# A change to a kernel

A Trainium2 kernel in raw Bass. Each change is traced through the code before it is run; then its result is given, and at the end why.

## The inputs

From the reference program:

~~~python
kernel_name = 'mk_adaln_d1_jaxref_r8_ed65a6'
_drawn_inputs = setup_inputs
def setup_inputs(seed: int=0):
    np.random.seed(seed)
    _w = jnp.asarray
    def _L0_attn_setup():
        import jax, jax.numpy as jnp
        import numpy as np
        H = 512
        D = H // 4
        key = jax.random.key(seed)
        k1, k2, k3, k4, k5 = jax.random.split(key, 5)
        x = jax.random.normal(k1, (4, 512, H), dtype=jnp.float32)
        s_in = 1.0 / np.sqrt(H)
        Wqkv = jax.random.normal(k2, (H, 3 * D), dtype=jnp.float32) * s_in
        bqkv = jax.random.normal(k3, (3 * D,), dtype=jnp.float32) * 0.01
        Wo = jax.random.normal(k4, (D, H), dtype=jnp.float32) * (1.0 / np.sqrt(D))
        bo = jax.random.normal(k5, (H,), dtype=jnp.float32) * 0.01
        return {'x': x, 'Wqkv': Wqkv, 'bqkv': bqkv, 'Wo': Wo, 'bo': bo}
    _L0_attn_in = _L0_attn_setup()
    def _L0_ffn_setup():
        import jax, jax.numpy as jnp
        import numpy as np
        NUM_EXPERTS = 4
        HIDDEN = 512
        RANK = 8
        ALPHA = 8.0
        SCALE = ALPHA / RANK
        key = jax.random.key(seed)
        ks = jax.random.split(key, 6)
        B, T, H, E, R = (4, 512, HIDDEN, NUM_EXPERTS, RANK)
        x = jax.random.normal(ks[0], (B, T, H), dtype=jnp.float32)
        W_up = jax.random.normal(ks[1], (H, H), dtype=jnp.float32) / np.sqrt(H)
        gate_w = jax.random.normal(ks[2], (E, H), dtype=jnp.float32) / np.sqrt(H)
        expert_bias = jnp.zeros((E,), dtype=jnp.float32)
        lora_A = jax.random.normal(ks[3], (E, R, H), dtype=jnp.float32) / np.sqrt(H)
        lora_B = jax.random.normal(ks[4], (E, H, R), dtype=jnp.float32) * 0.01
        return {'x': x, 'W_up': W_up, 'gate_w': gate_w, 'expert_bias': expert_bias, 'lora_A': lora_A, 'lora_B': lora_B}
    _L0_ffn_in = _L0_ffn_setup()
    _L0_c = _w((lambda *s: np.random.randn(*s).astype(np.float32) * 0.05)(4, 512))
    _L0_wmod = _w((lambda *s: np.random.randn(*s).astype(np.float32) * 0.05)(512, 6 * 512) * 512 ** (-0.5))
    _d = {'L0_attn_x': _L0_attn_in['x'], 'L0_attn_Wqkv': _L0_attn_in['Wqkv'], 'L0_attn_bqkv': _L0_attn_in['bqkv'], 'L0_attn_Wo': _L0_attn_in['Wo'], 'L0_attn_bo': _L0_attn_in['bo'], 'L0_ffn_W_up': _L0_ffn_in['W_up'], 'L0_ffn_gate_w': _L0_ffn_in['gate_w'], 'L0_ffn_expert_bias': _L0_ffn_in['expert_bias'], 'L0_ffn_lora_A': _L0_ffn_in['lora_A'], 'L0_ffn_lora_B': _L0_ffn_in['lora_B'], 'L0_c': _L0_c, 'L0_wmod': _L0_wmod}
    _x0 = _d['L0_attn_x']
    _d['L0_attn_x'] = jax.random.normal(jax.random.fold_in(jax.random.key(seed), 1), (4, 512, 512), dtype=_x0.dtype)
    del _x0
    return _d
def setup_inputs(seed=0):
    import zlib
    import numpy as np
    out = dict(_drawn_inputs(seed))
    spreads = {'L0_ffn_expert_bias': (0.0, 0.8)}
    factors = {'L0_attn_Wqkv': 2.671,
     'L0_attn_bqkv': 8.0,
     'L0_attn_Wo': 2.689,
     'L0_attn_bo': 8.0,
     'L0_ffn_gate_w': 8.0,
     'L0_ffn_lora_A': 8.0,
     'L0_ffn_lora_B': 8.0}
    for name, (base, spread) in spreads.items():
        noise = np.random.default_rng([zlib.crc32(name.encode()), seed]).standard_normal(out[name].shape)
        drawn = base * np.exp(spread * noise) if base else spread * noise
        out[name] = jnp.asarray(drawn.astype(out[name].dtype))
    for name, factor in factors.items():
        out[name] = (out[name] * factor).astype(out[name].dtype)
    return out
~~~

## The kernel

This version passes the check below. Parts that the changes do not touch are left out, as marked.

~~~python
from contextlib import ExitStack
import concourse.bass as bass
from concourse import mybir
ALU = mybir.AluOpType
ACT = mybir.ActivationFunctionType
AX_X = mybir.AxisListType.X
F32 = mybir.dt.float32
F32R = mybir.dt.float32r
P = 128
B = 4
T = 512
H = 512
D = 128
E = 4
R = 8
NT = T // P
NK = H // P
ER = E * R
GZ = E + ER
LAST = B - 1
LN_EPS = 1e-5
SCORE_SCALE = float(D) ** -0.5
GATE_FLOOR = 0.25
SEQ = ("ca", "sa", "ga", "cb", "sb", "gb")
SECTION = {"sa": 0, "ca": 1, "ga": 2, "sb": 3, "cb": 4, "gb": 5}
GATE_STEPS = 4
Z_STEPS = 6
ZROWS = 3 * ER
EQ_AT, FIRST_AT, ZM_AT = 160, 192, 256
def psum_plan():
    order = [
        (5, "cT"), (6, "mod", "ca"), (0, "x1T", 0, 0), (1, "x1T", 0, 1), (2, "x1T", 0, 2), (3, "x1T", 0, 3),
        (4, "qkv", 0, 0), (5, "qkv", 0, 1), (7, "qkv", 0, 2), (0, "mod", "sa"), (1, "qb_row"), (2, "mod", "ga"),
        (3, "qb_col"),
        (6, "S", 0, 0), (0, "S", 0, 1), (1, "S", 0, 2), (3, "S", 0, 3), (4, "V", 0), (5, "gate_row", "ga"),
        (7, "x1T", 1, 0), (2, "x1T", 1, 1), (5, "x1T", 1, 2), (4, "x1T", 1, 3),
# ... lines 37 to 44 left out
    for b in range(1, B):
        last = b == LAST
# ... lines 47 to 51 left out
            order += [(m[kt], "x1T", b + 1, kt) for kt in range(NK)]
        order += [(m[4], "zl", b - 1)] + [(m[t], "PT", b, t) for t in range(NT)] + [(f[1], "F", b - 1, 1)]
        order += [(m[0], "O", b), (m[4], "zT", b - 1), (f[2], "F", b - 1, 2)]
        order += [(m[i], "Y", b, t) for t, i in enumerate((1, 2, 3, 0))] + [(f[0], "F", b - 1, 3)]
        if not last:
            order += [(m[i], "qkv", b + 1, j) for j, i in enumerate((4, 1, 2))]
            order += [(m[3], "x2T", b, 0), (m[0], "x2T", b, 1), (f[1], "x2T", b, 2), (f[2], "x2T", b, 3), (f[0], "gz", b)]
            m, f = (m[3], m[0], m[4], m[1], m[2]), (f[1], f[2], f[0])
        else:
            order += [(m[i], "x2T", b, kt) for kt, i in enumerate((4, 1, 2, 3))] + [(m[0], "gz", b)]
            order += [(f[1], "F", b, 0), (m[4], "zl", b), (f[2], "F", b, 1), (m[4], "zT", b), (f[0], "F", b, 2),
                      (m[1], "F", b, 3)]
    place, earlier, holds = {}, {}, [None] * 8
    for bank, *name in order:
        place[tuple(name)] = bank
        earlier[tuple(name)] = holds[bank]
        holds[bank] = tuple(name)
    return place, earlier
def adaln_block(nc: bass.Bass, x, wqkv, bqkv, wo, bo, wup, gate_w, expert_bias, lora_a, lora_b, c, wmod, out):
    place, earlier = psum_plan()
    with ExitStack() as ctx:
        def sb(name, shape, dt=F32):
            return ctx.enter_context(nc.sbuf_tensor(name, shape, dt))
        def sem(name):
            return ctx.enter_context(nc.semaphore(name))
        bank = [ctx.enter_context(nc.psum_tensor(f"bank{i}", [P, 512], F32)) for i in range(8)]
        ident = sb("ident", [P, P])
# ... lines 79 to 88 left out
        modT = {s: sb(f"modT_{s}", [P, NK, B]) for s in ("ca", "cb")}
# ... lines 90 to 117 left out
        xn2_p = sb("xn2_p", [P, NT, H])
# ... lines 119 to 122 left out
        h2hi = sb("h2hi", [P, NK, T], F32R)
        h2lo = sb("h2lo", [P, NK, T], F32R)
# ... lines 125 to 131 left out
        gz = sb("gz", [2 * GZ, T])
# ... lines 133 to 135 left out
        zT = sb("zT", [P, T], F32R)
# ... lines 137 to 176 left out
        S = {n: sem(n) for n in names}
        def at(*name):
            return bank[place[name]]
        def emptied(kind, *of):
            if kind == "mod":
                return {"ca": ("modT_ready", 1), "sa": ("sa_split_ready", 2), "ga": ("gate_step", 1),
                        "cb": ("modT_ready", 2), "sb": ("sb_split_ready", 2), "gb": ("gate_step", GATE_STEPS + 1)}[of[0]]
            if kind == "gate_row":
                return "gates_ready", ("ga", "gb").index(of[0]) + 1
            b, i = (*of, 0, 0)[:2]
            return {
                "cT": ("silu_step", 4), "gateA": ("gzw_lo_ready", 1), "loraB": ("lb_ready", 1),
                "wupT": ("wup_lo_ready", b + 1), "qb_row": ("qb_row_ready", 1), "qb_col": ("qb_sum_ready", 1),
                "fb": ("fb_rows_ready", 1), "gzb": ("gzb_sum_ready", 1),
                "x1T": ("h1_lo", NK * b + i + 1), "x2T": ("h2_lo", NK * b + i + 1),
                "qkv": ("vT_ready", b + 1) if i == 2 else ("qk_lo_ready", 2 * b + i + 1),
                "V": ("v_lo_ready", b + 1), "S": ("p_ready", NT * b + i + 1), "PT": ("pt_lo", NT * b + i + 1),
                "O": ("o_lo_ready", b + 1), "Y": ("x2_ready", NT * b + i + 1),
                "gz": ("gz_ready", b + 1), "zl": ("zst_ready", 2 * b + 2), "zT": ("zT_ready", b + 1),
                "F": ("f_gb_ready", NT * b + i + 1),
            }[kind]
        silu = silu_tmp[:, 0, :].rearrange("p (k b) -> p k b", k=NK)
        gates_dram = nc.dram_tensor("gates_dram", (2, B, H), F32).ap()
        def xn1_done(engine, b, t=NT):
            if b < 2:
                engine.wait_ge(S["xn1_ready"], NT * b + t)
            else:
                engine.wait_ge(S["xn1_late_ready"], NT * (b - 2) + t)
# ... lines 205 to 210 left out
            def load_first(s):
                for kt in range(NK):
                    sp.dma_start(raw[s][:, kt, :], wmod_v[SECTION[s]][:, kt, :]).then_inc(first_mod_in[s][kt], 16)
            def wait_used(s):
                sp.wait_ge(S["mod_psum"], SEQ.index(s) + 1)
            def write_gate(i):
                sp.wait_ge(S["gates_ready"], i + 1)
                sp.dma_start(gates_dram[i], gates[:, i, :]).then_inc(gates_out, 16)
                sp.wait_ge(gates_out, 16 * (i + 1))
# ... lines 220 to 278 left out
        def _(pe):
            def keep_warm(dst, n):
                for _ in range(n):
                    nc.tensor.matmul(dst[:, 0:P], ident[:], ident[:], start=True, stop=True)
            def open_bank(*name):
                before = earlier[name]
                if before is not None:
                    ready, count = emptied(*before)
                    pe.wait_ge(S[ready], count)
                return at(*name)
            def products(dst, pairs, first=True, last=True):
                total = 3 * len(pairs)
                i = 0
                for (w_hi, w_lo), (m_hi, m_lo) in pairs:
                    for w, m in ((w_hi, m_lo), (w_lo, m_hi), (w_hi, m_hi)):
                        mm = nc.tensor.matmul(dst, w, m, start=first and i == 0, stop=last and i == total - 1)
                        i += 1
                return mm
# ... lines 297 to 313 left out
            def gate_to_rows(s):
                i = ("ga", "gb").index(s)
                dst = open_bank("gate_row", s)
                pe.wait_ge(S["gate_col_ready"], i + 1)
                for kt in range(NK):
                    mm = nc.tensor.transpose(dst[0:B, kt * P:(kt + 1) * P], gate_col[:, i, kt, :], ident[:])
                mm.then_inc(S["gate_row_psum"], 1)
# ... lines 321 to 328 left out
            def qkv_shift_columns():
                dst = open_bank("qb_col")
                pe.wait_ge(S["qb_row_ready"], 1)
                for j in range(3):
                    mm = nc.tensor.transpose(dst[:, j * 2 * B:(j + 1) * 2 * B], qb_row[:, j * D:(j + 1) * D],
                                             ident[0:2 * B, 0:2 * B])
                mm.then_inc(S["qb_col_psum"], 1)
# ... lines 336 to 343 left out
            def x1_transposes(b):
                xn1_done(pe, b)
                for kt in range(NK):
                    dst = open_bank("x1T", b, kt)
                    for t in range(NT):
                        mm = nc.tensor.transpose(dst[:, t * P:(t + 1) * P], xn1[:, t, kt * P:(kt + 1) * P], ident[:])
                    mm.then_inc(S["x1T_psum"], 1)
            def qkv(b, kts):
                for kt in kts:
                    if b == 0:
                        pe.wait_ge(S["wqkv_hi_ready"], kt + 1)
                        pe.wait_ge(S["wqkv_lo_ready"], kt + 1)
                    pe.wait_ge(S["h1_hi"], NK * b + kt + 1)
                    pe.wait_ge(S["h1_lo"], NK * b + kt + 1)
                    for j in range(3):
                        f = slice(j * D, (j + 1) * D)
                        dst = open_bank("qkv", b, j) if kt == 0 else at("qkv", b, j)
                        mm = products(dst[:], [((wqkv_hi[:, kt, f], wqkv_lo[:, kt, f]), (h1hi[:, kt, :], h1lo[:, kt, :]))],
                                      first=kt == 0, last=kt == NK - 1)
                        if kt == NK - 1:
                            mm.then_inc(S["qkv_psum"], 1)
# ... lines 365 to 377 left out
            def v_transposes(b):
                dst = open_bank("V", b)
                pe.wait_ge(S["vT_ready"], b + 1)
                for t in range(NT):
                    mm = nc.tensor.transpose(dst[:, t * D:(t + 1) * D], vT[:, t * P:(t + 1) * P], ident[:])
                mm.then_inc(S["V_psum"], 1)
            def p_transposes(b):
                for t in range(NT):
                    dst = open_bank("PT", b, t)
                    pe.wait_ge(S["p_ready"], NT * b + t + 1)
                    for kt in range(NT):
                        mm = nc.tensor.transpose(dst[:, kt * P:(kt + 1) * P], xn2_p[:, t, kt * P:(kt + 1) * P], ident[:])
                    mm.then_inc(S["PT_psum"], 1)
# ... lines 391 to 405 left out
                    q = slice(t * P, (t + 1) * P)
                    products(dst[:], [((o_hi[:, q], o_lo[:, q]), (wo_hi[:], wo_lo[:]))]).then_inc(S["Y_psum"], 1)
            def x2_transposes(b):
                pe.wait_ge(S["xn2_ready"], NT * (b + 1))
                for kt in range(NK):
                    dst = open_bank("x2T", b, kt)
                    for t in range(NT):
                        mm = nc.tensor.transpose(dst[:, t * P:(t + 1) * P], xn2_p[:, t, kt * P:(kt + 1) * P], ident[:])
                    mm.then_inc(S["x2T_psum"], 1)
            def last_x2_transposes():
                b = LAST
                for t in range(NT):
                    pe.wait_ge(S["xn2_ready"], NT * b + t + 1)
                    for kt in range(NK):
                        dst = open_bank("x2T", b, kt) if t == 0 else at("x2T", b, kt)
                        mm = nc.tensor.transpose(dst[:, t * P:(t + 1) * P], xn2_p[:, t, kt * P:(kt + 1) * P], ident[:])
                        if t == NT - 1:
                            mm.then_inc(S["x2T_psum"], 1)
            def gate_and_lora_a(b):
                dst = open_bank("gz", b)
                if b == 0:
                    pe.wait_ge(S["gzw_hi_ready"], 1)
                    pe.wait_ge(S["gzw_lo_ready"], 1)
                for kt in range(NK):
                    w = gzw[:, kt, :, :].rearrange("p a g -> p (a g)")
                    pe.wait_ge(S["h2_hi"], NK * b + kt + 1)
                    nc.tensor.matmul(dst[0:2 * GZ, :], w, h2hi[:, kt, :], start=kt == 0, stop=False)
                    pe.wait_ge(S["h2_lo"], NK * b + kt + 1)
                    mm = nc.tensor.matmul(dst[0:2 * GZ, :], w, h2lo[:, kt, :], start=False, stop=kt == NK - 1)
                mm.then_inc(S["gz_psum"], 1)
            def z_to_tokens(b):
                dst = open_bank("zl", b)
                if b == 0:
                    pe.wait_ge(S["fold_ready"], 1)
                pe.wait_ge(S["gz_ready"], b + 1)
                for t in range(NT):
                    mm = nc.tensor.matmul(dst[:, t * GZ:(t + 1) * GZ], gz[:, t * P:(t + 1) * P], fold[:],
                                          start=True, stop=True)
                mm.then_inc(S["zl_psum"], 1)
            def z_transposes(b):
                dst = open_bank("zT", b)
                pe.wait_ge(S["zsel_ready"], 2 * b + 1)
                pe.wait_ge(S["zst_ready"], 2 * (b + 1))
                for t in range(NT):
                    mm = nc.tensor.transpose(dst[:, t * P:(t + 1) * P], zst[:, t].bitcast(F32), ident[:])
                mm.then_inc(S["zT_psum"], 1)
            def up(b, t, kts=range(NK)):
                dst = open_bank("F", b, t) if kts[0] == 0 else at("F", b, t)
                if b == 0 and t == 0 and kts[0] == 0:
                    pe.wait_ge(S["wup_hi_ready"], NK)
                    pe.wait_ge(S["wup_lo_ready"], NK)
                q = slice(t * P, (t + 1) * P)
                products(dst[:], [((h2hi[:, kt, q], h2lo[:, kt, q]), (wup_hi[:, kt, :], wup_lo[:, kt, :]))
                                  for kt in kts], first=kts[0] == 0, last=False)
            def lora_up(b, t):
                if b == 0 and t == 0:
                    pe.wait_ge(S["lb_ready"], 1)
                    pe.wait_ge(S["fb_rows_ready"], 1)
                if t == 0:
                    pe.wait_ge(S["zT_ready"], b + 1)
                nc.tensor.matmul(at("F", b, t)[:], zT[:, t * P:(t + 1) * P], lbw[:], start=False,
                                 stop=True).then_inc(S["F_psum"], 1)
            def gate_transposes():
                dst = open_bank("gateA")
# ... lines 470 to 474 left out
            def lora_b_transposes():
# ... lines 476 to 480 left out
                mm.then_inc(S["loraB_psum"], 1)
            def w_up_transposes(kts):
                pe.wait_ge(wup_in, 16)
                for kt in kts:
# ... lines 485 to 547 left out
            for b in range(1, B):
# ... lines 549 to 561 left out
                up(b - 1, 1)
                pv(b)
                z_transposes(b - 1)
                up(b - 1, 2, (0, 1))
                out_projection(b)
                lora_up(b - 1, 0)
                lora_up(b - 1, 1)
                up(b - 1, 2, (2, 3))
                lora_up(b - 1, 2)
                up(b - 1, 3)
                lora_up(b - 1, 3)
                if not last:
                    qkv(b + 1, (0, 1))
                    x2_transposes(b)
                    qkv(b + 1, (2, 3))
                    gate_and_lora_a(b)
            b = LAST
            last_x2_transposes()
            gate_and_lora_a(b)
            up(b, 0)
            z_to_tokens(b)
            up(b, 1)
            z_transposes(b)
            up(b, 2, (0, 1))
            lora_up(b, 0)
            lora_up(b, 1)
            up(b, 2, (2, 3))
            lora_up(b, 2)
            up(b, 3)
            lora_up(b, 3)
        @block.scalar
        def _(act):
            def h1_high(b, kts=range(NK)):
                for kt in kts:
                    act.wait_ge(S["x1T_psum"], NK * b + kt + 1)
                    if b == 0 and kt == 0:
                        act.wait_ge(S["modT_ready"], 1)
                    if b and kt == 0:
                        act.wait_ge(S["qkv_psum"], 3 * b)
                    nc.scalar.activation(h1hi[:, kt, :], at("x1T", b, kt)[:], ACT.Copy,
                                         scale=modT["ca"][:, kt, b:b + 1]).then_inc(S["h1_hi"], 1)
            def gate_rows_evacuate(s):
                i = ("ga", "gb").index(s)
                act.wait_ge(S["gate_row_psum"], i + 1)
                nc.scalar.activation(gates[:, i, :], at("gate_row", s)[0:B, :], ACT.Copy).then_inc(S["gates_ready"], 1)
            def qkv_evacuate(b):
                for j in range(2):
                    act.wait_ge(S["qkv_psum"], 3 * b + j + 1)
                    if b:
                        act.wait_ge(S["S_psum"], NT * b)
                    if b == 0 and j == 0:
                        act.wait_ge(S["qb_ready"], 1)
                    nc.scalar.activation(qk_hi[:, j, :], at("qkv", b, j)[:], ACT.Identity,
                                         bias=qb[:, j, b:b + 1]).then_inc(S["qk_hi_ready"], 1)
                act.wait_ge(S["qkv_psum"], 3 * b + 3)
                if b:
                    act.wait_ge(S["V_psum"], b)
                nc.scalar.activation(vT[:], at("qkv", b, 2)[:], ACT.Identity,
                                     bias=qb[:, 2, b:b + 1]).then_inc(S["vT_ready"], 1)
            def v_evacuate(b):
                act.wait_ge(S["V_psum"], b + 1)
                if b:
                    act.wait_ge(S["O_psum"], b)
                nc.scalar.activation(v_hi[:].rearrange("p t d -> p (t d)"), at("V", b)[:],
                                     ACT.Copy).then_inc(S["v_hi_ready"], 1)
# ... lines 627 to 635 left out
            def pt_high(b, tiles=range(NT)):
                for t in tiles:
# ... lines 638 to 640 left out
                    nc.scalar.activation(phi[:, :, t * P:(t + 1) * P],
                                         at("PT", b, t)[:].rearrange("p (k q) -> p k q", k=NT),
                                         ACT.Copy).then_inc(S["pt_hi"], 1)
            def o_high(b):
                act.wait_ge(S["O_psum"], b + 1)
                if b:
                    act.wait_ge(S["Y_psum"], NT * b)
                nc.scalar.activation(o_hi[:], at("O", b)[:], ACT.Copy).then_inc(S["o_hi_ready"], 1)
            def ln1_normalise(b):
                for t in range(NT):
                    act.wait_ge(S["ln1_shift"], NT * (b - 2) + t + 1)
                    if t == 0:
                        act.wait_ge(S["x1T_psum"], NK * b)
                        if b == 2:
                            act.wait_ge(S["wupT_psum"], NK)
                    nc.scalar.activation(xn1[:, t, :], xs[:, b, t, :], ACT.Identity, bias=shift[:, 0, t:t + 1],
                                         scale=rstd[:, 0, t:t + 1]).then_inc(S["xn1_late_ready"], 1)
            def wqkv_high(kt):
                act.wait_ge(wqkv_in[kt], 16)
                nc.scalar.activation(wqkv_hi[:, kt, :], raw["wqkv"][:, kt, 0:3 * D], ACT.Copy).then_inc(S["wqkv_hi_ready"], 1)
            def ln2_normalise(b, tiles=range(NT)):
                for t in tiles:
                    act.wait_ge(S["ln2_shift"], NT * b + t + 1)
                    if t == 0:
                        act.wait_ge(S["PT_psum"], NT * (b + 1))
                    nc.scalar.activation(xn2_p[:, t, :], xs[:, b, t, :], ACT.Identity, bias=shift[:, 1, t:t + 1],
                                         scale=rstd[:, 1, t:t + 1]).then_inc(S["xn2_ready"], 1)
            def h2_high(b):
                for kt in range(NK):
                    act.wait_ge(S["x2T_psum"], NK * b + kt + 1)
                    if kt == 0:
                        if b:
                            act.wait_ge(S["F_psum"], NT * b)
                        else:
                            act.wait_ge(S["modT_ready"], 2)
                    nc.scalar.activation(h2hi[:, kt, :], at("x2T", b, kt)[:], ACT.Copy,
                                         scale=modT["cb"][:, kt, b:b + 1]).then_inc(S["h2_hi"], 1)
            def wo_high(b):
                act.wait_ge(S["wo_ga_ready"], b + 1)
                if b:
                    act.wait_ge(S["Y_psum"], NT * b)
                nc.scalar.activation(wo_hi[:], wo_ga[:], ACT.Copy).then_inc(S["wo_hi_ready"], 1)
            def gz_evacuate(b):
                act.wait_ge(S["gz_psum"], b + 1)
                if b:
                    act.wait_ge(S["zl_psum"], b)
                else:
                    act.wait_ge(S["gz_bias_ready"], 1)
                nc.scalar.activation(gz[:], at("gz", b)[0:2 * GZ, :], ACT.Identity,
                                     bias=gz_bias[:, b:b + 1]).then_inc(S["gz_ready"], 1)
            def zT_evacuate(b):
                act.wait_ge(S["zT_psum"], b + 1)
                if b:
                    act.wait_ge(S["F_psum"], NT * b)
                nc.scalar.activation(zT[:], at("zT", b)[:], ACT.Copy).then_inc(S["zT_ready"], 1)
            def wup_high(kts):
                for kt in kts:
                    act.wait_ge(S["wupT_psum"], kt + 1)
                    nc.scalar.activation(wup_hi[:, kt, :], at("wupT", kt)[:], ACT.Copy).then_inc(S["wup_hi_ready"], 1)
            act.wait_ge(S["cT_psum"], 1)
            nc.scalar.activation(silu_tmp[:, 0, :], at("cT")[:, 0:NK * B], ACT.Exp, scale=-1.0).then_inc(S["silu_step"], 1)
            wqkv_high(0)
            wqkv_high(1)
# ... lines 704 to 708 left out
            act.wait_ge(S["qb_row_psum"], 1)
            nc.scalar.activation(qb_row[:], at("qb_row")[0:2 * B, 0:3 * D], ACT.Copy).then_inc(S["qb_row_ready"], 1)
            qkv_evacuate(0)
            softmax(0, (0, 1, 2))
# ... lines 713 to 725 left out
            nc.scalar.activation(gzw[:, :, 0, :], at("gateA")[:, 0:NK * GZ].rearrange("p (k g) -> p k g", k=NK),
                                 ACT.Copy).then_inc(S["gzw_hi_ready"], 1)
            act.wait_ge(S["loraB_psum"], 1)
            nc.scalar.activation(lbw[0:ZROWS, :], at("loraB")[0:ZROWS, :], ACT.Copy).then_inc(S["lb_hi_ready"], 1)
            wo_high(1)
            act.wait_ge(S["fb_psum"], 1)
            nc.scalar.activation(fb_hi[ZROWS:P, :].bitcast(F32R), at("fb")[ZROWS:P, :], ACT.Copy).then_inc(S["fb_hi_ready"], 1)
            ln1_normalise(2)
            gz_evacuate(0)
            for b in range(1, B):
# ... lines 736 to 739 left out
                if b == 1:
                    gate_rows_evacuate("gb")
                if not last:
                    h1_high(b + 1)
                pt_high(b)
                o_high(b)
                zT_evacuate(b - 1)
                if b + 2 < B:
                    ln1_normalise(b + 2)
                ln2_normalise(b)
                if not last:
                    wo_high(b + 1)
                h2_high(b)
                if not last:
                    qkv_evacuate(b + 1)
                gz_evacuate(b)
            zT_evacuate(LAST)
        @block.vector
        def _(dve):
            def ln1_stats(b, tiles):
                for t in tiles:
                    if b == 0:
                        dve.wait_ge(x0_in[t], 16)
                    elif t == 0:
                        dve.wait_ge(x_in[b], 16)
# ... lines 765 to 773 left out
            def first_ln1_aggregate(t):
                dve.wait_ge(S["ln1_stats"], t + 1)
                nc.vector.bn_aggr(moments[:, 0, t, :], stats[:, 0, t, :]).then_inc(S["ln1_aggr"], 1)
            def first_ln1_variance(t):
                dve.wait_ge(S["ln1_aggr"], t + 1)
                nc.vector.tensor_scalar(var_eps[:, 0, t:t + 1], moments[:, 0, t, 1:2], LN_EPS, None,
                                        ALU.add).then_inc(S["ln1_var"], 1)
            def first_ln1_normalise(tiles):
                for t in tiles:
                    dve.wait_ge(S["ln1_rstd"], t + 1)
                    nc.vector.tensor_scalar(xn1[:, t, :], xs[:, 0, t, :], moments[:, 0, t, 0:1], rstd[:, 0, t:t + 1],
                                            ALU.subtract, ALU.mult).then_inc(S["xn1_ready"], 1)
            def second_ln1_normalise():
                dve.wait_ge(S["ln1_rstd"], NT + 1)
                dve.wait_ge(S["x1T_psum"], NK)
                for t in range(NT):
                    nc.vector.tensor_scalar(xn1[:, t, :], xs[:, 1, t, :], moments[:, 0, t, 0:1], rstd[:, 0, t:t + 1],
                                            ALU.subtract, ALU.mult).then_inc(S["xn1_ready"], 1)
            def section(s):
                dve.wait_ge(S["mod_psum"], SEQ.index(s) + 1)
                return at("mod", s)[:, 0:NK * B]
            def scale_columns(s):
                nc.vector.tensor_scalar(modT[s][:].rearrange("p k b -> p (k b)"), section(s), 1.0, None,
                                        ALU.add).then_inc(S["modT_ready"], 1)
                dve.wait_ge(S["modT_ready"], 1 + ("ca", "cb").index(s))
            def split_sa():
                total = section("sa").rearrange("p (k b) -> p k b", k=NK)
                nc.vector.tensor_copy(sa_split[:, :, 0, :], total).then_inc(S["sa_split_ready"], 1)
                dve.wait_ge(S["sa_split_ready"], 1)
                nc.vector.tensor_tensor(sa_split[:, :, 1, :], total, sa_split[:, :, 0, :].bitcast(F32),
                                        ALU.subtract).then_inc(S["sa_split_ready"], 1)
# ... lines 805 to 812 left out
            def gate_columns(s):
# ... lines 814 to 828 left out
                nc.vector.scalar_tensor_tensor(gate_col[:, i].rearrange("p k b -> p (k b)"), gate_tmp[:, 1, :], -1.0,
                                               gate_tmp[:, 2, :], ALU.add, ALU.mult).then_inc(S["gate_col_ready"], 1)
            def qkv_shift():
                dve.wait_ge(S["qb_col_psum"], 1)
# ... lines 833 to 846 left out
            def ffn_shift_rows():
                dve.wait_ge(S["fb_hi_ready"], 1)
                dve.wait_ge(S["pool_const"], 3)
                nc.vector.scalar_tensor_tensor(lbw[ZROWS:P, :], fb_hi[ZROWS:P, :], low_rows[ZROWS:P, :],
                                               at("fb")[ZROWS:P, :], ALU.mult, ALU.subtract).then_inc(S["fb_rows_ready"], 1)
            def h1_low(b, kts=range(NK)):
                for kt in kts:
                    dve.wait_ge(S["h1_hi"], NK * b + kt + 1)
                    nc.vector.scalar_tensor_tensor(h1lo[:, kt, :], at("x1T", b, kt)[:], modT["ca"][:, kt, b:b + 1],
                                                   h1hi[:, kt, :].bitcast(F32), ALU.mult,
                                                   ALU.subtract).then_inc(S["h1_lo"], 1)
            def h2_low(b):
                for kt in range(NK):
                    dve.wait_ge(S["h2_hi"], NK * b + kt + 1)
                    nc.vector.scalar_tensor_tensor(h2lo[:, kt, :], at("x2T", b, kt)[:], modT["cb"][:, kt, b:b + 1],
                                                   h2hi[:, kt, :].bitcast(F32), ALU.mult,
                                                   ALU.subtract).then_inc(S["h2_lo"], 1)
            def qk_low(b):
                for j in range(2):
                    dve.wait_ge(S["qk_hi_ready"], 2 * b + j + 1)
                    nc.vector.scalar_tensor_tensor(qk_lo[:, j, :], at("qkv", b, j)[:], qb[:, j, b:b + 1],
                                                   qk_hi[:, j, :].bitcast(F32), ALU.add,
                                                   ALU.subtract).then_inc(S["qk_lo_ready"], 1)
            def v_low(b):
                dve.wait_ge(S["v_hi_ready"], b + 1)
                nc.vector.tensor_tensor(v_lo[:].rearrange("p t d -> p (t d)"), at("V", b)[:],
                                        v_hi[:].bitcast(F32).rearrange("p t d -> p (t d)"),
                                        ALU.subtract).then_inc(S["v_lo_ready"], 1)
            def maxima(b):
                for t in range(NT):
# ... lines 877 to 879 left out
                    nc.vector.tensor_scalar(neg_max[:, t:t + 1], row_max[:, t:t + 1], -SCORE_SCALE, None,
                                            ALU.mult).then_inc(S["negmax_ready"], 1)
            def pt_low(b, tiles=range(NT)):
                for t in tiles:
                    dve.wait_ge(S["pt_hi"], NT * b + t + 1)
                    q = slice(t * P, (t + 1) * P)
                    nc.vector.tensor_tensor(plo[:, :, q], at("PT", b, t)[:].rearrange("p (k q) -> p k q", k=NT),
                                            phi[:, :, q].bitcast(F32), ALU.subtract).then_inc(S["pt_lo"], 1)
            def inverse_sums(b):
                dve.wait_ge(S["p_ready"], NT * (b + 1))
                nc.vector.reciprocal(row_inv[:], row_sum[:]).then_inc(S["inv_ready"], 1)
            def o_low(b):
                dve.wait_ge(S["o_hi_ready"], b + 1)
                nc.vector.tensor_tensor(o_lo[:], at("O", b)[:], o_hi[:].bitcast(F32),
                                        ALU.subtract).then_inc(S["o_lo_ready"], 1)
            def residual(b, t):
                if t == 0:
                    dve.wait_ge(S["inv_ready"], b + 1)
                dve.wait_ge(S["Y_psum"], NT * b + t + 1)
                dve.wait_ge(S["xb_ready"], NT * b + t + 1)
                nc.vector.scalar_tensor_tensor(xs[:, b, t, :], at("Y", b, t)[:], row_inv[:, t:t + 1],
                                               xs[:, b, t, :], ALU.mult, ALU.add).then_inc(S["x2_ready"], 1)
            def ln2_moments(b, t):
                if b and t == 0:
                    dve.wait_ge(S["ln2_shift"], NT * b)
                dve.wait_ge(S["x2_ready"], NT * b + t + 1)
                nc.vector.bn_stats(stats[:, 1, t, :], xs[:, b, t, :]).then_inc(S["ln2_stats"], 1)
                dve.wait_ge(S["ln2_stats"], NT * b + t + 1)
                nc.vector.bn_aggr(moments[:, 1, t, :], stats[:, 1, t, :]).then_inc(S["ln2_aggr"], 1)
                dve.wait_ge(S["ln2_aggr"], NT * b + t + 1)
                nc.vector.tensor_scalar(var_eps[:, 1, t:t + 1], moments[:, 1, t, 1:2], LN_EPS, None,
                                        ALU.add).then_inc(S["ln2_var"], 1)
            def choose_expert(b):
                done = Z_STEPS * b
                zl = at("zl", b)[:, 0:NT * GZ].rearrange("p (t g) -> p t g", t=NT)
                equal = at("zl", b)[:, EQ_AT:EQ_AT + NT * E].rearrange("p (t e) -> p t e", t=NT)
                first = at("zl", b)[:, FIRST_AT:FIRST_AT + NT * E].rearrange("p (t e) -> p t e", t=NT)
                zm = at("zl", b)[:, ZM_AT:ZM_AT + NT * ER].rearrange("p (t z) -> p t z", t=NT)
                dve.wait_ge(S["zl_psum"], b + 1)
                nc.vector.reduce_max(z_max[:, 0, :], zl[:, :, 0:E], AX_X).then_inc(S["z_step"], 1)
                dve.wait_ge(S["z_step"], done + 1)
                nc.vector.tensor_tensor(equal, zl[:, :, 0:E], z_max[:, 0, :].unsqueeze(2).to_broadcast([P, NT, E]),
                                        ALU.is_equal).then_inc(S["z_step"], 1)
                dve.wait_ge(S["z_step"], done + 2)
                nc.vector.tensor_tensor(first, equal, first_wins[:], ALU.mult).then_inc(S["z_step"], 1)
                dve.wait_ge(S["z_step"], done + 3)
                nc.vector.reduce_max(z_max[:, 1, :], first, AX_X).then_inc(S["z_step"], 1)
                dve.wait_ge(S["z_step"], done + 4)
                nc.vector.tensor_tensor(z_arg[:], first, z_max[:, 1, :].unsqueeze(2).to_broadcast([P, NT, E]),
                                        ALU.is_equal).then_inc(S["z_step"], 1)
                dve.wait_ge(S["z_step"], done + 5)
                nc.vector.tensor_tensor(zm.rearrange("p t (e r) -> p t e r", e=E),
                                        zl[:, :, E:GZ].rearrange("p t (e r) -> p t e r", e=E),
                                        z_arg[:].unsqueeze(3).to_broadcast([P, NT, E, R]),
                                        ALU.mult).then_inc(S["z_step"], 1)
                if b:
                    dve.wait_ge(S["zT_psum"], b)
                else:
                    dve.wait_ge(S["pool_const"], 2)
                shifts = zst[:, :, ZROWS:ZROWS + 4 * B].bitcast(F32).rearrange("p t (k b) -> p t k b", k=4)
                nc.vector.memset(shifts[:, :, :, b], -1.0).then_inc(S["zsel_ready"], 1)
                if b:
                    nc.vector.memset(shifts[:, :, :, b - 1], 0.0).then_inc(S["zsel_ready"], 1)
                dve.wait_ge(S["z_step"], done + 6)
                twice = zst[:, :, 0:4 * ER].rearrange("p t (a s z) -> p t a s z", a=2, s=2)[:, :, :, 0, :]
                nc.vector.tensor_copy(twice, zm.unsqueeze(2).to_broadcast([P, NT, 2, ER])).then_inc(S["zst_ready"], 1)
                dve.wait_ge(S["zst_ready"], 2 * b + 1)
                nc.vector.tensor_tensor(zst[:, :, ER:2 * ER], zm, zst[:, :, 0:ER].bitcast(F32),
                                        ALU.subtract).then_inc(S["zst_ready"], 1)
            def gate_ffn(b, t):
                n = NT * b + t
                dve.wait_ge(S["F_psum"], n + 1)
                if t == 0:
                    dve.wait_ge(gb_bc_in[b % 2], 16 * (b // 2 + 1))
                if n >= 4:
                    dve.wait_ge(S["out_ready"], n - 3)
                nc.vector.tensor_tensor(f_gb[:, n % 4, :], at("F", b, t)[:], gb_bc[:, b % 2, :],
                                        ALU.mult).then_inc(S["f_gb_ready"], 1)
            def wup_low(kts):
                for kt in kts:
                    dve.wait_ge(S["wup_hi_ready"], kt + 1)
                    nc.vector.tensor_tensor(wup_lo[:, kt, :], at("wupT", kt)[:], wup_hi[:, kt, :].bitcast(F32),
                                            ALU.subtract).then_inc(S["wup_lo_ready"], 1)
# ... lines 963 to 1019 left out
            nc.vector.tensor_tensor(gzw[:, :, 1, :], at("gateA")[:, 0:NK * GZ].rearrange("p (k g) -> p k g", k=NK),
                                    gzw[:, :, 0, :].bitcast(F32), ALU.subtract).then_inc(S["gzw_lo_ready"], 1)
            dve.wait_ge(S["lb_hi_ready"], 1)
            nc.vector.tensor_tensor(lbw[2 * ER:ZROWS, :], at("loraB")[2 * ER:ZROWS, :],
                                    lbw[2 * ER:ZROWS, :].bitcast(F32), ALU.subtract).then_inc(S["lb_ready"], 1)
            ln1_stats(2, (0, 1, 2, 3))
            ln1_moments(2)
# ... lines 1027 to 1029 left out
            for b in range(1, B):
# ... lines 1031 to 1038 left out
                if b + 2 < B:
                    ln1_stats(b + 2, (0, 1, 2, 3))
                    ln1_moments(b + 2)
                o_low(b)
                residual(b, 0)
                ln2_moments(b, 0)
                gate_ffn(b - 1, 0)
                residual(b, 1)
                ln2_moments(b, 1)
                residual(b, 2)
                ln2_moments(b, 2)
                if not last:
                    gate_ffn(b - 1, 1)
                residual(b, 3)
                ln2_moments(b, 3)
                if last:
                    gate_ffn(b - 1, 1)
                gate_ffn(b - 1, 2)
                gate_ffn(b - 1, 3)
                h2_low(b)
                if not last:
                    qk_low(b + 1)
            choose_expert(LAST)
            gate_ffn(LAST, 0)
            gate_ffn(LAST, 1)
            for t in (2, 3):
                gate_ffn(LAST, t)
                n = NT * LAST + t
                dve.wait_ge(S["f_gb_ready"], n + 1)
                nc.vector.tensor_tensor(xs[:, LAST, t, :], xs[:, LAST, t, :], f_gb[:, n % 4, :],
                                        ALU.add).then_inc(last_out_ready, 1)
        @block.gpsimd
        def _(pool):
            def ln1_deviation(b):
                pool.wait_ge(S["ln1_var"], NT + b)
                nc.gpsimd.tensor_tensor(rstd[:, 0, :], var_eps[:, 0, :], neg_half[:], ALU.pow).then_inc(S["ln1_rstd"], 1)
            def first_ln1_deviation(t):
                pool.wait_ge(S["ln1_var"], t + 1)
                if t == 0:
                    pool.wait_ge(S["dve_const"], 1)
                nc.gpsimd.tensor_tensor(rstd[:, 0, t:t + 1], var_eps[:, 0, t:t + 1], neg_half[:, 0:1],
                                        ALU.pow).then_inc(S["ln1_rstd"], 1)
            def ln1_offset(b):
                pool.wait_ge(S["ln1_rstd"], NT + b)
                for t in range(NT):
                    nc.gpsimd.tensor_scalar(shift[:, 0, t:t + 1], moments[:, 0, t, 0:1], rstd[:, 0, t:t + 1], -1.0,
                                            ALU.mult, ALU.mult).then_inc(S["ln1_shift"], 1)
            def output_weights(b):
                pool.wait_ge(ga_bc_in[b % 2], 16 * (b // 2 + 1))
# ... lines 1088 to 1090 left out
                else:
                    pool.wait_ge(S["wo_hi_ready"], b)
                    pool.wait_ge(S["wo_lo_ready"], b)
                nc.gpsimd.tensor_tensor(wo_ga[:], wo_raw[:], ga_bc[:, b % 2, :], ALU.mult).then_inc(S["wo_ga_ready"], 1)
                if b:
                    pool.wait_ge(S["xb_ready"], NT * b)
                nc.gpsimd.tensor_tensor(gabo[:], bo_bc[:], ga_bc[:, b % 2, :], ALU.mult).then_inc(S["gabo_ready"], 1)
            def split_output_weights(b):
                pool.wait_ge(S["wo_hi_ready"], b + 1)
                nc.gpsimd.tensor_tensor(wo_lo[:], wo_ga[:], wo_hi[:].bitcast(F32), ALU.subtract).then_inc(S["wo_lo_ready"], 1)
            def add_output_bias(b, tiles=range(NT)):
                pool.wait_ge(S["gabo_ready"], b + 1)
                xn1_done(pool, b)
                for t in tiles:
                    nc.gpsimd.tensor_tensor(xs[:, b, t, :], xs[:, b, t, :], gabo[:], ALU.add).then_inc(S["xb_ready"], 1)
            def ln2_deviation(b, tiles):
                for t in tiles:
                    n = NT * b + t + 1
                    pool.wait_ge(S["ln2_var"], n)
                    if b:
                        pool.wait_ge(S["xn2_ready"], NT * b)
                    nc.gpsimd.tensor_tensor(rstd[:, 1, t:t + 1], var_eps[:, 1, t:t + 1], neg_half[:, 0:1],
                                            ALU.pow).then_inc(S["ln2_rstd"], 1)
                    pool.wait_ge(S["ln2_rstd"], n)
                    nc.gpsimd.tensor_scalar(shift[:, 1, t:t + 1], moments[:, 1, t, 0:1], rstd[:, 1, t:t + 1], -1.0,
                                            ALU.mult, ALU.mult).then_inc(S["ln2_shift"], 1)
            def wqkv_low(kt):
                pool.wait_ge(S["wqkv_hi_ready"], kt + 1)
                nc.gpsimd.tensor_tensor(wqkv_lo[:, kt, :], raw["wqkv"][:, kt, 0:3 * D], wqkv_hi[:, kt, :].bitcast(F32),
                                        ALU.subtract).then_inc(S["wqkv_lo_ready"], 1)
            def outputs(b, tiles):
                for t in tiles:
                    n = NT * b + t
                    pool.wait_ge(S["f_gb_ready"], n + 1)
                    nc.gpsimd.tensor_tensor(xs[:, b, t, :], xs[:, b, t, :], f_gb[:, n % 4, :], ALU.add).then_inc(S["out_ready"], 1)
            nc.gpsimd.memset(ident[:], 0.0).then_inc(S["const_ready"], 1)
            pool.wait_ge(S["const_ready"], 1)
            nc.gpsimd.affine_select(out=ident[:], in_=ident[:], compare_op=ALU.not_equal, fill=1.0, base=0,
# ... lines 1129 to 1148 left out
            for b in range(1, B):
                last = b == LAST
                add_output_bias(b)
                if not last:
                    output_weights(b + 1)
                if b + 2 < B:
                    ln1_deviation(b + 2)
                    ln1_offset(b + 2)
                ln2_deviation(b, (0, 1))
                outputs(b - 1, (0,))
                ln2_deviation(b, (2,))
                outputs(b - 1, (1,))
                ln2_deviation(b, (3,))
                if not last:
                    split_output_weights(b + 1)
                outputs(b - 1, (2, 3))
            outputs(LAST, (0, 1))
_INS = ["L0_attn_x", "L0_attn_Wqkv", "L0_attn_bqkv", "L0_attn_Wo", "L0_attn_bo", "L0_ffn_W_up", "L0_ffn_gate_w",
        "L0_ffn_expert_bias", "L0_ffn_lora_A", "L0_ffn_lora_B", "L0_c", "L0_wmod"]
def kernel(**inputs):
    import numpy as _np
    import concourse.bacc as _bacc
    from concourse.bass_utils import run_bass_kernel_spmd as _run
    nc = _bacc.Bacc("TRN2", target_bir_lowering=False, num_devices=1)
    arrays, args = {}, []
    for name in _INS:
        a = _np.ascontiguousarray(inputs[name])
        arrays[f"in_{name}_dram"] = a
        args.append(nc.dram_tensor(f"in_{name}_dram", a.shape, mybir.dt.from_np(a.dtype), kind="ExternalInput").ap())
    out = nc.dram_tensor("out_0_dram", (B, T, H), F32, kind="ExternalOutput").ap()
# ... lines 1179 to 1182 left out
~~~

## The check

Each version is built for the chip and then run in the instruction-level simulator with its race detector on. The run must end, and the outputs must be finite and agree with the reference within bounds. A version can fail by a data race, a semaphore race, a deadlock, NaN or inf, wrong values, a read of memory that it has not written, or a refusal by the build. The simulator fills memory that was never written with NaN and refuses most reads of bytes that still belong to an earlier tile.

## Change 1, to the kernel above

~~~diff
--- before.py
+++ after.py
@@ -58,9 +58,9 @@
             order += [(m[3], "x2T", b, 0), (m[0], "x2T", b, 1), (f[1], "x2T", b, 2), (f[2], "x2T", b, 3), (f[0], "gz", b)]
             m, f = (m[3], m[0], m[4], m[1], m[2]), (f[1], f[2], f[0])
         else:
-            order += [(m[i], "x2T", b, kt) for kt, i in enumerate((4, 1, 2, 3))] + [(m[0], "gz", b)]
-            order += [(f[1], "F", b, 0), (m[4], "zl", b), (f[2], "F", b, 1), (m[4], "zT", b), (f[0], "F", b, 2),
-                      (m[1], "F", b, 3)]
+            order += [(m[4], "x2T", b, 0), (m[1], "x2T", b, 1), (m[4], "x2T", b, 2), (m[2], "F", b, 0),
+                      (m[1], "x2T", b, 3), (m[3], "F", b, 1), (m[0], "gz", b), (m[4], "zl", b), (f[1], "F", b, 2),
+                      (m[1], "zT", b), (f[2], "F", b, 3)]
     place, earlier, holds = {}, {}, [None] * 8
     for bank, *name in order:
         place[tuple(name)] = bank
@@ -188,7 +188,7 @@
                 "cT": ("silu_step", 4), "gateA": ("gzw_lo_ready", 1), "loraB": ("lb_ready", 1),
                 "wupT": ("wup_lo_ready", b + 1), "qb_row": ("qb_row_ready", 1), "qb_col": ("qb_sum_ready", 1),
                 "fb": ("fb_rows_ready", 1), "gzb": ("gzb_sum_ready", 1),
-                "x1T": ("h1_lo", NK * b + i + 1), "x2T": ("h2_lo", NK * b + i + 1),
+                "x1T": ("h1_lo", NK * b + i + 1), "x2T": ("h2_lo", NK * b + (i + 1 if b < LAST else NK * (i + 1))),
                 "qkv": ("vT_ready", b + 1) if i == 2 else ("qk_lo_ready", 2 * b + i + 1),
                 "V": ("v_lo_ready", b + 1), "S": ("p_ready", NT * b + i + 1), "PT": ("pt_lo", NT * b + i + 1),
                 "O": ("o_lo_ready", b + 1), "Y": ("x2_ready", NT * b + i + 1),
@@ -412,25 +412,29 @@
                     for t in range(NT):
                         mm = nc.tensor.transpose(dst[:, t * P:(t + 1) * P], xn2_p[:, t, kt * P:(kt + 1) * P], ident[:])
                     mm.then_inc(S["x2T_psum"], 1)
-            def last_x2_transposes():
-                b = LAST
-                for t in range(NT):
-                    pe.wait_ge(S["xn2_ready"], NT * b + t + 1)
-                    for kt in range(NK):
-                        dst = open_bank("x2T", b, kt) if t == 0 else at("x2T", b, kt)
-                        mm = nc.tensor.transpose(dst[:, t * P:(t + 1) * P], xn2_p[:, t, kt * P:(kt + 1) * P], ident[:])
-                        if t == NT - 1:
-                            mm.then_inc(S["x2T_psum"], 1)
+            def last_x2_transposes(t):
+                dst = open_bank("x2T", LAST, t)
+                pe.wait_ge(S["xn2_ready"], NT * LAST + t + 1)
+                for kt in range(NK):
+                    mm = nc.tensor.transpose(dst[:, kt * P:(kt + 1) * P], xn2_p[:, t, kt * P:(kt + 1) * P], ident[:])
+                mm.then_inc(S["x2T_psum"], 1)
+            def h2_tile(t):
+                pe.wait_ge(S["h2_hi"], NK * LAST + NK * (t + 1))
+                pe.wait_ge(S["h2_lo"], NK * LAST + NK * (t + 1))
             def gate_and_lora_a(b):
                 dst = open_bank("gz", b)
                 if b == 0:
                     pe.wait_ge(S["gzw_hi_ready"], 1)
                     pe.wait_ge(S["gzw_lo_ready"], 1)
+                if b == LAST:
+                    h2_tile(NT - 1)
                 for kt in range(NK):
                     w = gzw[:, kt, :, :].rearrange("p a g -> p (a g)")
-                    pe.wait_ge(S["h2_hi"], NK * b + kt + 1)
+                    if b < LAST:
+                        pe.wait_ge(S["h2_hi"], NK * b + kt + 1)
                     nc.tensor.matmul(dst[0:2 * GZ, :], w, h2hi[:, kt, :], start=kt == 0, stop=False)
-                    pe.wait_ge(S["h2_lo"], NK * b + kt + 1)
+                    if b < LAST:
+                        pe.wait_ge(S["h2_lo"], NK * b + kt + 1)
                     mm = nc.tensor.matmul(dst[0:2 * GZ, :], w, h2lo[:, kt, :], start=False, stop=kt == NK - 1)
                 mm.then_inc(S["gz_psum"], 1)
             def z_to_tokens(b):
@@ -454,6 +458,8 @@
                 if b == 0 and t == 0 and kts[0] == 0:
                     pe.wait_ge(S["wup_hi_ready"], NK)
                     pe.wait_ge(S["wup_lo_ready"], NK)
+                if b == LAST and kts[0] == 0:
+                    h2_tile(t)
                 q = slice(t * P, (t + 1) * P)
                 products(dst[:], [((h2hi[:, kt, q], h2lo[:, kt, q]), (wup_hi[:, kt, :], wup_lo[:, kt, :]))
                                   for kt in kts], first=kts[0] == 0, last=False)
@@ -568,7 +574,13 @@
                 lora_up(b - 1, 1)
                 up(b - 1, 2, (2, 3))
                 lora_up(b - 1, 2)
-                up(b - 1, 3)
+                if last:
+                    last_x2_transposes(0)
+                    up(b - 1, 3, (0, 1))
+                    last_x2_transposes(1)
+                    up(b - 1, 3, (2, 3))
+                else:
+                    up(b - 1, 3)
                 lora_up(b - 1, 3)
                 if not last:
                     qkv(b + 1, (0, 1))
@@ -576,18 +588,20 @@
                     qkv(b + 1, (2, 3))
                     gate_and_lora_a(b)
             b = LAST
-            last_x2_transposes()
+            last_x2_transposes(2)
+            up(b, 0)
+            last_x2_transposes(3)
+            up(b, 1, (0, 1))
             gate_and_lora_a(b)
-            up(b, 0)
+            up(b, 1, (2, 3))
             z_to_tokens(b)
-            up(b, 1)
+            up(b, 2)
             z_transposes(b)
-            up(b, 2, (0, 1))
+            up(b, 3, (0, 1))
             lora_up(b, 0)
             lora_up(b, 1)
-            up(b, 2, (2, 3))
+            up(b, 3, (2, 3))
             lora_up(b, 2)
-            up(b, 3)
             lora_up(b, 3)
         @block.scalar
         def _(act):
@@ -675,6 +689,13 @@
                             act.wait_ge(S["modT_ready"], 2)
                     nc.scalar.activation(h2hi[:, kt, :], at("x2T", b, kt)[:], ACT.Copy,
                                          scale=modT["cb"][:, kt, b:b + 1]).then_inc(S["h2_hi"], 1)
+            def last_h2_high(t):
+                q = slice(t * P, (t + 1) * P)
+                act.wait_ge(S["x2T_psum"], NK * LAST + t + 1)
+                act.wait_ge(S["F_psum"], NT * (LAST - 1) + t + 1)
+                for kt in range(NK):
+                    nc.scalar.activation(h2hi[:, kt, q], at("x2T", LAST, t)[:, kt * P:(kt + 1) * P], ACT.Copy,
+                                         scale=modT["cb"][:, kt, LAST:B]).then_inc(S["h2_hi"], 1)
             def wo_high(b):
                 act.wait_ge(S["wo_ga_ready"], b + 1)
                 if b:
@@ -746,12 +767,19 @@
                 zT_evacuate(b - 1)
                 if b + 2 < B:
                     ln1_normalise(b + 2)
-                ln2_normalise(b)
                 if not last:
+                    ln2_normalise(b)
                     wo_high(b + 1)
-                h2_high(b)
-                if not last:
+                    h2_high(b)
                     qkv_evacuate(b + 1)
+                else:
+                    ln2_normalise(b, (0, 1))
+                    last_h2_high(0)
+                    ln2_normalise(b, (2,))
+                    last_h2_high(1)
+                    ln2_normalise(b, (3,))
+                    last_h2_high(2)
+                    last_h2_high(3)
                 gz_evacuate(b)
             zT_evacuate(LAST)
         @block.vector
@@ -860,6 +888,13 @@
                     dve.wait_ge(S["h2_hi"], NK * b + kt + 1)
                     nc.vector.scalar_tensor_tensor(h2lo[:, kt, :], at("x2T", b, kt)[:], modT["cb"][:, kt, b:b + 1],
                                                    h2hi[:, kt, :].bitcast(F32), ALU.mult,
+                                                   ALU.subtract).then_inc(S["h2_lo"], 1)
+            def last_h2_low(t):
+                q = slice(t * P, (t + 1) * P)
+                for kt in range(NK):
+                    dve.wait_ge(S["h2_hi"], NK * LAST + NK * t + kt + 1)
+                    nc.vector.scalar_tensor_tensor(h2lo[:, kt, q], at("x2T", LAST, t)[:, kt * P:(kt + 1) * P],
+                                                   modT["cb"][:, kt, LAST:B], h2hi[:, kt, q].bitcast(F32), ALU.mult,
                                                    ALU.subtract).then_inc(S["h2_lo"], 1)
             def qk_low(b):
                 for j in range(2):
@@ -1045,18 +1080,24 @@
                 gate_ffn(b - 1, 0)
                 residual(b, 1)
                 ln2_moments(b, 1)
+                if last:
+                    last_h2_low(0)
                 residual(b, 2)
                 ln2_moments(b, 2)
-                if not last:
+                if last:
+                    last_h2_low(1)
+                else:
                     gate_ffn(b - 1, 1)
                 residual(b, 3)
                 ln2_moments(b, 3)
                 if last:
+                    last_h2_low(2)
+                    last_h2_low(3)
                     gate_ffn(b - 1, 1)
                 gate_ffn(b - 1, 2)
                 gate_ffn(b - 1, 3)
-                h2_low(b)
                 if not last:
+                    h2_low(b)
                     qk_low(b + 1)
             choose_expert(LAST)
             gate_ffn(LAST, 0)
~~~

### Trace

1. The hunks in order.
 - `psum_plan`: for b = 3, re-places x2T, F, gz, zl and zT over banks m and f.
 - `emptied`: the x2T count on `h2_lo` for b = 3 becomes 12 + 4(i+1).
 - `last_x2_transposes(t)`: one bank per token tile instead of per kt. `h2_tile(t)` is new; `gate_and_lora_a` and `up` use it at b = 3.
 - PE loop: for b = 3, x2 transposes 0 and 1 are woven around `up(2, 3)`. The PE tail is reordered.
 - ACT: `last_h2_high(t)` is new (x2T_psum, F_psum, h2_hi). The last-trip order interleaves it with `ln2_normalise`.
 - DVE: `last_h2_low(t)` is new (h2_hi, h2_lo). The last trip puts tiles 0, 1, 2, 3 between residuals, moments and `gate_ffn(2, 1)`.
 - The gpsimd block is not altered.

2. Bank plan for b = 3. x2T(3,0) opens m[4], last held by zT(2), so it waits `zT_ready` 3. x2T(3,1) opens m[1], last held by Y(3,0) (`enumerate((1, 2, 3, 0))` gives t = 0 to m[1]), so it waits `x2_ready` 13. x2T(3,2) reopens m[4] after x2T(3,0) and waits `h2_lo` 12 + 4 = 16, exactly the four increments of tile 0. F(3,0) is in m[2] after Y(3,1): `x2_ready` 14. x2T(3,3) is in m[1] after x2T(3,1): `h2_lo` 20. F(3,1) in m[3] waits `x2_ready` 15, and gz in m[0] waits `x2_ready` 16. zl in m[4] waits for x2T(3,2): `h2_lo` 24. F(3,2) and F(3,3) use f[1] and f[2], held by F(2,1) and F(2,2). zT in m[1] waits `h2_lo` 28. PE opens these in the listed order. The counts agree with their holders.

3. Does the early overwrite of `h2hi` hit batch 2's readers? `last_h2_high(t)` writes only column slice q of tile t. It waits `S["F_psum"], NT * (LAST - 1) + t + 1`, which is 9 for t = 0 and 12 for t = 3. F_psum increments on `lora_up(2, t)`, behind `up(2, t)` on PE, and the Trainium skill states that matmuls complete in program order. `gate_and_lora_a(2)`, the whole-row reader, is earlier on PE and waited on `h2_lo` 12, so `h2_low(2)` is finished as well. `last_h2_low` follows `h2_hi`, so its `h2lo` writes inherit that order. No overlap.

4. Shapes: `h2hi[:, kt, q]` is [128,128], the PSUM slice is [128,128], and the scale `modT["cb"][:, kt, LAST:B]` is [128,1]. The DVE form has one PSUM tensor plus SBUF operands. These are legal for both engines. The written bytes are those that `up(3, t)` and `gate_and_lora_a(3)` read, after `h2_tile` waits 12 + 4(t+1).

5. ACT and DVE now share one bank within a tile: after `h2_hi` 13, DVE reads columns 0..127 of x2T(3,0) while ACT may read columns 128..255 of the same bank. The Trainium skill's PSUM page says two engines on one bank and quadrant at once collide, reads against reads included. The old form gave every kt its own bank. This is a real chip hazard; whether the detector reports two reads is not shown. It stays a possible fault, and depends on timing overlap.

6. First trips in the last iteration. DVE does `residual(3, 0)`, `ln2_moments(3, 0)`, `gate_ffn(2, 0)` (f_gb_ready 9), `residual(3, 1)`, `ln2_moments(3, 1)` (ln2_var 14), then `last_h2_low(0)`. Pool runs `ln2_deviation(3, (0, 1))`, giving ln2_shift 14. ACT runs `ln2_normalise(3, (0, 1))`: xn2_ready 14. PE, after `lora_up(2, 2)`, transposes tile 0: x2T_psum 13. ACT's `last_h2_high(0)` finds 13 and F_psum 9 and raises h2_hi to 16. DVE raises h2_lo to 16. Tile 0 closes.

7. Middle trip. DVE does `residual(3, 2)` and `ln2_moments(3, 2)` (ln2_var 15), then `last_h2_low(1)` waits h2_hi 17. ACT next does `ln2_normalise(b, (2,))`, waiting ln2_shift 15. Pool after tile 1 does `outputs(b - 1, (0,))`, waiting f_gb_ready 9, which is met, then `ln2_deviation(b, (2,))`: ln2_shift 15. ACT gives xn2_ready 15. Tile 1's transpose comes before `up(2, 3, (2, 3))` and needs xn2_ready 14; x2T_psum becomes 14. `last_h2_high(1)` needs F_psum 10, from `lora_up(2, 1)`, already issued; h2_hi reaches 20. `last_h2_low(1)` ends with h2_lo 20.

8. Last trips. DVE does `residual(3, 3)` and `ln2_moments(3, 3)`: ln2_var 16. Then, under `if last:`, come `last_h2_low(2)`, `last_h2_low(3)` and only afterwards `gate_ffn(b - 1, 1)`. `last_h2_low(2)` waits h2_hi 12 + 8 + 1 = 21.
 ACT after `last_h2_high(1)` runs `ln2_normalise(b, (3,))` first, waiting `S["ln2_shift"], NT * b + t + 1` = 16, and only then `last_h2_high(2)`.
 The sixteenth ln2_shift comes from Pool's `ln2_deviation(b, (3,))`. In Pool's unaltered order that stands behind `outputs(b - 1, (1,))`, with n = 4·2 + 1 = 9: `pool.wait_ge(S["f_gb_ready"], n + 1)` waits 10.

9. Can f_gb_ready reach 10 another way? Its increments come from `gate_ffn`: four for batch 0, four for batch 1, and 9 from `gate_ffn(2, 0)`. The tenth is `gate_ffn(2, 1)`, still behind `last_h2_low(2)` on the DVE queue. The printed loop holds all four `gate_ffn(b - 1, ...)` calls of a trip, so the unprinted lines at the trip's start do not owe one.
 The cycle is: DVE waits for h2_hi 21 from ACT; ACT waits for ln2_shift 16 from Pool; Pool waits for f_gb_ready 10 from DVE. Each waits at its queue head.
 Before the change, `gate_ffn(2, 1)` followed `ln2_moments(3, 3)` directly, with F_psum 10 its main wait, so Pool was released. The new calls in between close the cycle.

10. PE cannot break it: tile 2 can be transposed with xn2_ready 15 and h2_lo 16, but ACT is stuck ahead of `last_h2_high(2)`. Also, `up(3, 0)` needs only tile 0, and `last_x2_transposes(3)` waits xn2_ready 16, so PE stalls as well.

11. Ranking. The cycle of steps 8 and 9 holds on every schedule, since it rests only on queue order and counts. The shared-bank read of step 5 comes earlier in time, but is two reads in disjoint columns and only possible. The forecast is a hang in the last batch with DVE, ACT and Pool each waiting on the next.

Verdict before the run: it deadlocks (chance of passing: 3 in 100).

### Result

The version failed with a data race.

~~~text
PsumBankConflict: PSUM bank conflict (core 0): DVE READ(bank1) and the earlier Activation READ(bank1) both use PSUM bank 1, partitions 0-31, and nothing orders them: the earlier instruction is Activation instruction #131 and engine DVE is only synchronized with Activation instructions through #128.
Prior Instruction I-1746 : ACT Activation out=[dt.float32r@h2hi_set+1536:[[2048, 128], [1, 128]]] in=[dt.float32@bank1_set+384:[[512, 128], [1, 128]], 0, dt.float32@modT_cb_set+15:[[16, 128], [1, 1]], 0] func=ActivationFunctionType.Copy  update:S[h2_hi]++1
Current Instruction I-2350 : DVE TensorScalarPtr wait:S[h2_hi]>=13 out=[dt.float32r@h2lo_set:[[2048, 128], [1, 128]]] in=[dt.float32@bank1_set:[[512, 128], [1, 128]], dt.float32@modT_cb_set+3:[[16, 128], [1, 1]], dt.float32@h2hi_set:[[2048, 128], [1, 128]]] op0=AluOpType.mult reverse0=False op1=AluOpType.subtract reverse1=False apply_transpose=False is_tensor_scalar_addr=False is_scalar_tensor_tensor=True is_tensor_tensor_scan=False negate_second_output=False  update:S[h2_lo]++1
~~~

## Trying a fix

Step 5 found it: Activation #131 reads bank1+384, tile 0's fourth block, while DVE, released at `h2_hi` 13, reads the first. `last_h2_low(t)` must await all four increments. The cycle of steps 8 and 9 remains behind it; `gate_ffn(b - 1, 1)` must precede `last_h2_low(2)`.

~~~diff
--- before.py
+++ after.py
@@ -892,6 +892,6 @@
             def last_h2_low(t):
                 q = slice(t * P, (t + 1) * P)
-                for kt in range(NK):
-                    dve.wait_ge(S["h2_hi"], NK * LAST + NK * t + kt + 1)
+                dve.wait_ge(S["h2_hi"], NK * LAST + NK * (t + 1))
+                for kt in range(NK):
                     nc.vector.scalar_tensor_tensor(h2lo[:, kt, q], at("x2T", LAST, t)[:, kt * P:(kt + 1) * P],
                                                    modT["cb"][:, kt, LAST:B], h2hi[:, kt, q].bitcast(F32), ALU.mult,
@@ -1092,7 +1092,7 @@
                 ln2_moments(b, 3)
                 if last:
+                    gate_ffn(b - 1, 1)
                     last_h2_low(2)
                     last_h2_low(3)
-                    gate_ffn(b - 1, 1)
                 gate_ffn(b - 1, 2)
                 gate_ffn(b - 1, 3)
~~~

DVE now starts a tile's bank only after ACT's four reads, and ACT's next tile lies in the other bank; reuse of a bank passes through `h2_lo` and PE. The moved `gate_ffn(2, 1)` needs `F_psum` 10 and `out_ready` 6, both independent of tile 2, so Pool gets `f_gb_ready` 10 and reaches `ln2_shift` 16. The stronger waits could close another cycle, but the counts 16, 20, 24 and 28 are all reachable. Left-out placements are the remaining, smaller risk. Chance of passing: 90 in 100.

The patched version passed the check.

The run confirms that the patched version passes; it was not run on a chip. The patch cures the bank conflict. It gives up the overlap of DVE's first blocks with ACT's later blocks of the same tile. The `gate_ffn` move was not tested alone. Its "must precede" is too strong: by the printed waits, Pool's `outputs(b - 1, (1,))` could instead go after `ln2_deviation(b, (3,))` in the last trip. "Must await all four increments" is too strong as well: what is needed is that each of ACT's reads of the bank is ordered before or after each of DVE's, and the one wait is a simple way to get that.

## Why change 1 failed

The rule is in the message and the Trainium skill's PSUM page: two engines may not use one bank and quadrant together, reads of disjoint columns included. Before the change each kt had its own bank, so `NK * b + kt + 1` covered ACT's one read. A chip would be harmed when the reads overlap: errors and wrong data. For the cycle, a queue must not wait on work that needs its own later instruction.

The trace in hindsight. Step 5 had the place but set it aside: "whether the detector reports two reads is not shown. It stays a possible fault". It cited the rule that reads against reads collide, then treated the conflict as a matter of timing. The check is on ordering: a first wait of 13 against four ACT reads leaves three unordered, whatever the timing. Step 6, "Tile 0 closes", followed counts only.

Step 11 called the bank conflict earlier in time yet ranked the hang first. Tile 0 is reached before the tile 2 waits of steps 8 and 9, so the conflict is met first.

The cycle of steps 8 and 9 holds on recount, but no run showed it as a hang. The patched version does not have it: `gate_ffn(b - 1, 1)` now stands ahead of `last_h2_low(2)`.

To carry over. When a change packs blocks that had a PSUM bank each into one shared bank, recheck every per-block wait between the engines that use it: any two accesses by different engines to the same bank and quadrant must be ordered one way or the other, two reads included.
